# A change to a kernel

A Trainium2 kernel in raw Bass. Each change is traced through the code before it is run; then its result is given, and at the end why.

## The kernel

This version passes the check below. Parts that the changes do not touch are left out, as marked.

~~~python
import concourse.bass as bass
from concourse import mybir
from contextlib import ExitStack
F32 = mybir.dt.float32
BF16 = mybir.dt.bfloat16
F16 = mybir.dt.float16
I32 = mybir.dt.int32
I16 = mybir.dt.int16
ALU = mybir.AluOpType
ACT = mybir.ActivationFunctionType
AX = mybir.AxisListType
N = 3125
NT = 25
NP = 3136
NL = N - 24 * 128
E = 100000
NPC = NP + 12
CH = 128
NC = 782
EP = NC * CH
W = 4
WS = 2
LH = 795
NW = NP // W
NI = NC + NW - 1
NJ = 14
D = 96
# ... lines 28 to 34 stand in the diff
    def __init__(self, sem):
        self.sem, self.n = sem, 0
    def up(self):
        self.n += 1
        return 1
class Kern:
    def __init__(self, nc, ctx):
        self.nc, self.ctx, self.sems = nc, ctx, {}
        self.own = {e: Count(self.S("step_" + e)) for e in "vapg"}
        self.PS = ctx.enter_context(nc.psum_tensor("PS", [128, 4096], F32))
    def S(self, name):
        if name not in self.sems:
            self.sems[name] = self.ctx.enter_context(self.nc.semaphore(name))
        return self.sems[name]
    def bank(self, i, n=1):
        return self.PS[:, 512 * i:512 * (i + n)]
    def sb(self, st, name, shape, dt):
        return st.enter_context(self.nc.sbuf_tensor(name, shape, dt))
def meet(e, K, k):
    e.sem_inc(K.S("meet"), 1)
    e.wait_ge(K.S("meet"), 5 * k)
def bcast_in(ap, n, m):
    return ap.unsqueeze(2).to_broadcast([ap.shape[0], n, m])
def bcast_out(ap, n, m):
    return ap.unsqueeze(1).to_broadcast([ap.shape[0], n, m])
def tiles(g):
    return min(4, NT - 4 * g)
def gsl(d_, g):
    return d_[:, 384 * g:384 * g + 96 * tiles(g)]
def fl(ap):
    return ap.rearrange("p t d -> p (t d)")
GI = 5
SETS = 80
SET = 4 * GI
BLOCK = 6 * SET
SLOTS = NJ * BLOCK
PRESENT = [g for g in range(4 * SETS) if GI * (g // 2) < (LH, NI - LH)[g % 2]]
INDEX = {g: i for i, g in enumerate(PRESENT)}
DEEP = 2
RING = 4
HIGH_AT = {3 if j == 1 else 6 * (j - 1) + 1: j for j in range(1, NJ)}
TURN_AT = {4 if j == 1 else 6 * (j - 1) + 3: j for j in range(1, NJ)}
# ... lines 77 to 86 stand in the diff
def before(g):
    return sum(1 for p in PRESENT if p < g)
def alloc_build(K, st):
    sb = K.sb
    K.iotaM = sb(st, "iotaM", [128, 25 * W], I16)
    K.iotaX = sb(st, "iotaX", [128, 128], I16)
    K.KL = sb(st, "KL", [128, RING, 2, BLOCK, 2], I16)
    K.GS = sb(st, "GS", [128, 2, CH], I32)
    K.GD = sb(st, "GD", [128, 2, CH], I32)
    K.dl = sb(st, "dl", [128, CH], F32)
    K.over = sb(st, "over", [128, CH], F32)
    K.under = sb(st, "under", [128, CH], F32)
    K.hi = sb(st, "hi", [128, 2, CH], I32)
    K.key = sb(st, "key", [128, CH], F32)
    K.va = sb(st, "va", [128, CH], F32)
    K.lo = sb(st, "lo", [128, 2, CH], F32)
    K.wI = [sb(st, "wI%d" % h, [b - a, BLOCK], I32) for h, (a, b) in enumerate(PARTS)]
    K.turnW = sb(st, "turnW", [BLOCK, BLOCK], F32)
    K.bankA = sb(st, "bankA", [7, 4], F32)
    K.ct_at = K.nc.lookup_mloc(K.CT).addr
    K.win = sb(st, "win", [BLOCK, NJ], F32)
    K.cI = sb(st, "cI", [BLOCK, NJ], I32)
    K.i4 = sb(st, "i4", [BLOCK, NJ], F32)
    K.jI = sb(st, "jI", [BLOCK, NJ], I32)
    K.row0 = sb(st, "row0", [1, BLOCK], F32)
    K.col0 = sb(st, "col0", [BLOCK, 1], F32)
    K.zf = sb(st, "zf", [128, 1], F32)
    K.onef = sb(st, "onef", [1, 1], F32)
    K.oneh = sb(st, "oneh", [128, 1], F16)
    K.lw = sb(st, "lw", [128, 7], I32)
    K.le = sb(st, "le", [128, 7], F32)
    K.cc = sb(st, "cc", [128, 7], I32)
    K.oneS = sb(st, "oneS", [128, DEEP, SET, 128], F16)
    K.mov = sb(st, "mov", [128, DEEP, SET, 25 * W], F16)
    K.cs = sb(st, "cs", [128, 4], F32)
    with ExitStack() as st2:
        K.iotaS = sb(st2, "iotaS", [128, SLOTS], I16)
# ... lines 124 to 134 stand in the diff
ZG1, ZG2 = 3500, 10500
ZV = ZG2 + 4500
ZA = ZV + 18500
def build_gpsimd(g, K):
    S, own = K.S, K.own["g"]
    g.iota(K.jI[:, :], [[12 * 4 * GI, NJ]], base=0, channel_multiplier=0).then_inc(S("iota"), 1)
    g.iota(K.cc[:, :], [[128, 7]], base=0, channel_multiplier=1).then_inc(S("iota"), 1)
    g.iota(K.iotaS[:, 0:BLOCK], [[GI, 12], [LH, 2], [1, GI]], base=0, channel_multiplier=0,
           allow_small_or_imprecise_dtypes=True).then_inc(S("iota"), 1)
    g.memset(K.identf[:, :], 0.0).then_inc(own.sem, own.up())
    g.wait_ge(own.sem, own.n)
    g.affine_select(out=K.identf[:, :], in_=K.identf[:, :], compare_op=ALU.not_equal, fill=1.0, base=0,
                    pattern=[[-1, 128]], channel_multiplier=1).then_inc(S("identf"), 1)
    g.wait_ge(S("identf"), 1)
    g.tensor_copy(K.identb[:, :], K.identf[:, :]).then_inc(S("identb"), 1)
    g.iota(K.iotaX[:, :], [[1, 128]], base=0, channel_multiplier=0,
           allow_small_or_imprecise_dtypes=True).then_inc(S("iota"), 1)
    g.iota(K.iotaM[:, :], [[1, 25 * W]], base=1, channel_multiplier=0,
           allow_small_or_imprecise_dtypes=True).then_inc(S("iota"), 1)
    g.iota(K.iotaS[:, BLOCK:SLOTS], [[GI, 12 * (NJ - 1)], [LH, 2], [1, GI]], base=GI * 12, channel_multiplier=0,
           allow_small_or_imprecise_dtypes=True).then_inc(S("iota"), 1)
    def gather(j):
        g.indirect_dma_start(out=K.GS[0:BLOCK, j % 2, :], out_offset=None, in_=K.srcp,
                             in_offset=bass.IndirectOffsetOnAxis(ap=K.cI[:, j:j + 1], axis=0)
                             ).then_inc(S("gs_in%d" % (j % 2)), 16)
        g.indirect_dma_start(out=K.GD[0:BLOCK, j % 2, :], out_offset=None, in_=K.dstp,
                             in_offset=bass.IndirectOffsetOnAxis(ap=K.cI[:, j:j + 1], axis=0)
                             ).then_inc(S("gd_in%d" % (j % 2)), 16)
    def keys(j):
        p = slice(0, BLOCK)
        g.wait_ge(S("gd_in%d" % (j % 2)), 16 * (j // 2 + 1))
        g.tensor_scalar(K.dl[p, :], K.GD[p, j % 2, :], K.win[:, j:j + 1], 1.0, ALU.subtract, ALU.add).then_inc(own.sem, own.up())
        g.wait_ge(own.sem, own.n)
        g.tensor_scalar(K.over[p, :], K.dl[p, :], 1.0, None, ALU.is_ge).then_inc(own.sem, own.up())
        g.tensor_scalar(K.under[p, :], K.dl[p, :], float(W), None, ALU.is_le).then_inc(own.sem, own.up())
        g.wait_ge(S("hi"), j + 1)
        g.tensor_scalar(K.key[p, :], K.hi[p, j % 2, :], 1.0, None, ALU.mult).then_inc(own.sem, own.up())
        g.wait_ge(own.sem, own.n)
        g.tensor_tensor(K.key[p, :], K.dl[p, :], K.key[p, :], ALU.add).then_inc(own.sem, own.up())
        g.tensor_tensor(K.over[p, :], K.over[p, :], K.under[p, :], ALU.mult).then_inc(own.sem, own.up())
        g.wait_ge(own.sem, own.n)
        if j:
            g.wait_ge(S("key_turned"), j)
        g.tensor_tensor(K.va[p, :], K.over[p, :], K.key[p, :], ALU.mult).then_inc(S("key"), 1)
    g.wait_ge(S("slot_w"), 1)
    gather(0)
    g.memset(K.CTf[:, 0:ZG1], 0.0).then_inc(S("zero"), 1)
    keys(0)
    g.wait_ge(S("slot_w"), 2)
    gather(1)
    g.memset(K.CTf[:, ZG1:ZG2], 0.0).then_inc(S("zero"), 1)
    for j in range(1, NJ):
        if j + 1 < NJ:
            if j + 1 == PARTS[2][0]:
                g.wait_ge(S("slot_w"), 3)
            g.wait_ge(S("key"), j)
            g.wait_ge(S("lo"), j)
            gather(j + 1)
        keys(j)
    g.wait_ge(S("key"), NJ)
    g.wait_ge(S("lo"), NJ)
def build_sync(q, K):
    S = K.S
    ends = K.dstp[:, CH - 1:CH]
    q.dma_start(K.lw[:, 0:6], ends[0:768, :].rearrange("(t p) s -> p (t s)", p=128),
                allow_slow_non_contiguous=True).then_inc(S("lw_in"), 16)
# ... lines 201 to 213 stand in the diff
    q.wait_ge(S("gs_out"), 16)
# ... lines 215 to 311 stand in the diff
    step = own.sem
    v.memset(K.lw[:, 6:7], 32000).then_inc(S("lw_set"), 1)
    v.memset(K.zf[:, :], 0.0).then_inc(S("zf"), 1)
    v.memset(K.onef[:, :], 1.0)
    for q in range(4):
        v.memset(K.bankA[:, q:q + 1], float(PSUM_AT + BANK_BYTES * q))
    v.memset(K.oneh[:, :], 1.0).then_inc(step, own.up())
    v.wait_ge(S("iota"), 3)
    v.tensor_scalar(K.row0[:, :], K.iotaS[0:1, 0:BLOCK], float(W), None, ALU.mult).then_inc(step, own.up())
    K.row0_at = own.n
    v.wait_ge(S("item0"), 1)
    v.tensor_copy(K.col0[:, :], K.bank(5)[0:BLOCK, 0:1]).then_inc(step, own.up())
    v.wait_ge(step, own.n)
    v.tensor_scalar(K.i4[:, :], K.jI[:, :], K.col0[:, 0:1], None, ALU.add).then_inc(step, own.up())
    v.wait_ge(S("lw_in"), 32)
    v.tensor_scalar(K.lw[:, :], K.lw[:, :], WS, None, ALU.logical_shift_right).then_inc(step, own.up())
    v.wait_ge(step, own.n)
    v.tensor_scalar(K.le[:, :], K.lw[:, :], float(NW - 1), None, ALU.min).then_inc(step, own.up())
    v.wait_ge(step, own.n)
    v.tensor_tensor(K.le[:, :], K.le[:, :], K.cc[:, :], ALU.add).then_inc(step, own.up())
    v.wait_ge(step, own.n)
    def passes(h, t):
        a, b = PARTS[h]
        v.tensor_scalar(K.past[:, t, 0:BLOCK * (b - a)], K.iotaS[:, BLOCK * a:BLOCK * b], K.le[:, t:t + 1], None, ALU.is_gt
                        ).then_inc(S("past"), 1)
    def slots(h):
        a, b = PARTS[h]
        cols, ps = slice(a, b), K.bank(4)[0:BLOCK, a:b]
        v.wait_ge(S("passed"), h + 1)
        v.scalar_tensor_tensor(out=K.win[:, cols], in0=ps, scalar=-float(W), in1=K.i4[:, cols], op0=ALU.mult, op1=ALU.add
                               ).then_inc(step, own.up())
        v.wait_ge(step, own.n)
        v.tensor_scalar(K.cI[:, cols], ps, float(NC - 1), None, ALU.min).then_inc(S("slot_w"), 1)
    def table(h):
        n = PARTS[h][1] - PARTS[h][0]
        v.wait_ge(S("windows"), h + 1)
        ps = K.bank(4)[0:n, 128:128 + BLOCK].rearrange("r (s q k) -> r s q k", q=4, k=GI)
        words = K.wI[h][:, :].rearrange("r (s w) -> r s w", w=SET)
        v.tensor_scalar(words[:, :, 0:4], ps[:, :, :, 0], float(K.ct_at), None, ALU.add).then_inc(step, own.up())
        banks = K.bankA[0:n, :].unsqueeze(1).unsqueeze(3).to_broadcast([n, BLOCK // SET, 4, GI - 1])
        v.tensor_tensor(words[:, :, 4:SET].rearrange("r s (q k) -> r s q k", q=4), ps[:, :, :, 1:GI], banks, ALU.add
                        ).then_inc(S("reg_set"), 1)
    for t in range(7):
        passes(0, t)
    v.wait_ge(S("identf"), 1)
    ident = K.identf[0:BLOCK, 0:BLOCK]
# ... lines 358 to 360 left out
    v.tensor_tensor(K.turnW[:, :].rearrange("p (m k) -> p m k", k=GI)[:, :, 1:GI],
                    ident.rearrange("p (m k) -> p m k", k=GI)[:, :, 1:GI], first, ALU.subtract).then_inc(step, own.up())
    v.wait_ge(step, own.n)
    rest = K.turnW[:, :].rearrange("p (m k) -> p m k", k=GI)[:, :, 1:GI]
    v.tensor_scalar(rest, rest, 4.0, None, ALU.mult).then_inc(step, own.up())
    slots(0)
    v.wait_ge(S("iota"), 6)
    v.wait_ge(S("passed"), 1)
    for t in range(7):
        passes(1, t)
    def one_hots(out, iota, key, n):
        v_in = iota.rearrange("p (c two) -> p c two", two=2).unsqueeze(1).to_broadcast([128, SET, n // 2, 2])
        k_in = key.unsqueeze(2).to_broadcast([128, SET, n // 2, 2])
        return v.tensor_tensor(out.rearrange("p e (c two) -> p e c two", two=2), v_in, k_in, ALU.is_equal)
    def high(j):
        p = slice(0, BLOCK)
        v.wait_ge(S("gs_in%d" % (j % 2)), 16 * (j // 2 + 1))
        if j >= 2:
            v.wait_ge(S("key"), j - 1)
            v.wait_ge(S("key_turned"), j - 1)
        v.tensor_scalar(K.hi[p, j % 2, :], K.GS[p, j % 2, :], 7, 2, ALU.logical_shift_right, ALU.logical_shift_left
                        ).then_inc(S("hi"), 1)
        v.wait_ge(S("hi"), j + 1)
        v.scalar_tensor_tensor(out=K.lo[p, j % 2, :], in0=K.hi[p, j % 2, :], scalar=-32.0, in1=K.GS[p, j % 2, :],
                               op0=ALU.mult, op1=ALU.add).then_inc(S("lo"), 1)
    high(0)
    slots(1)
    v.memset(K.CTf[:, ZG2:ZV], 0.0).then_inc(S("zero"), 1)
    table(0)
    soft = softmax_pieces(v, K)
    for s in range(SETS):
        j, o = s // 6, SET * (s % 6)
        v.wait_ge(S("items"), j + 1)
        if s >= DEEP:
            v.wait_ge(S("counted"), before(4 * (s - DEEP) + 4))
        one_hots(K.oneS[:, s % DEEP, :, :], K.iotaX[:, :], K.KL[:, j % RING, 1, o:o + SET, :], 128)
        one_hots(K.mov[:, s % DEEP, :, :], K.iotaM[:, :], K.KL[:, j % RING, 0, o:o + SET, :], 25 * W).then_inc(S("one_hot"), 1)
        if s == 0:
            table(1)
        if s in HIGH_AT:
            high(HIGH_AT[s])
        for t in PAST_AT.get(s, ()):
            passes(2, t)
# ... lines 404 to 410 stand in the diff
            next(soft)
    v.wait_ge(step, own.n)
def table_row(K, e, ety, s, at, low, top):
    j, o = s // 6, SET * (s % 6)
    h = 0 if j == 0 else 1 if j < PARTS[2][0] else 2
    r = j - PARTS[h][0]
    if s in (0, 6 * PARTS[1][0], 6 * PARTS[2][0]):
        e.wait_ge(K.S("reg_set"), h + 1)
    _, vals = K.nc.values_load_multi_w_load_instructions(
        K.wI[h][r:r + 1, o + at:o + at + 4], engines=[ety], min_val=low, max_val=top,
        skip_runtime_bounds_check_because="addresses made from a window's first destination by the staircase")
    return vals
def load_starts(K, e, ety, s):
    low, top = K.ct_at, K.ct_at + 2 * W * (NW - 3)
    return [(x.with_bounds(min_val=low, max_val=top, guaranteed_mod_val=0, out_of_modulus=2) - low) // 2
            for x in table_row(K, e, ety, s, 0, low, top)]
def load_inside(K, e, ety, g):
    low = PSUM_AT + BANK_BYTES * (g % 4)
    return [(x.with_bounds(min_val=low, max_val=low + 4 * REL_MAX, guaranteed_mod_val=0, out_of_modulus=4) - PSUM_AT) // 4
            for x in table_row(K, e, ety, g // 4, 4 + (GI - 1) * (g % 4), low, low + 4 * REL_MAX)]
def build_tensor(t, K):
    S, bank = K.S, K.bank
    t.wait_ge(K.own["v"].sem, K.row0_at)
    t.matmul(bank(5)[0:BLOCK, 0:1], K.row0[:, :], K.onef[:, :], start=True, stop=True).then_inc(S("item0"), 1)
    def sums(h):
        a, b = PARTS[h]
        for j in range(a, b):
            for t_ in range(7):
                if j == a:
                    t.wait_ge(S("past"), 7 * h + t_ + 1)
                m = t.matmul(bank(4)[0:BLOCK, j:j + 1], K.past[:, t_, BLOCK * (j - a):BLOCK * (j - a + 1)], K.oneh[:, :],
                             start=(t_ == 0), stop=(t_ == 6))
        m.then_inc(S("passed"), 1)
    def windows(h):
        a, b = PARTS[h]
        t.wait_ge(S("slot_w"), h + 1)
        if h:
            t.wait_ge(S("reg_set"), h)
        t.matmul(bank(4)[0:b - a, 128:128 + BLOCK], K.win[:, a:b], K.turnW[:, :], start=True, stop=True
                 ).then_inc(S("windows"), 1)
    def turn_items(j):
        t.wait_ge(S("key"), j + 1)
        if j:
            t.wait_ge(S("items"), j)
        t.transpose(bank(6)[:, 0:BLOCK], K.va[0:BLOCK, :], K.identf[0:BLOCK, 0:BLOCK])
        t.wait_ge(S("lo"), j + 1)
        t.transpose(bank(6)[:, BLOCK:2 * BLOCK], K.lo[0:BLOCK, j % 2, :], K.identf[0:BLOCK, 0:BLOCK]
                    ).then_inc(S("key_turned"), 1)
    def soft_turn(n, back):
        t.wait_ge(S("scan_v"), 2 * n + back + 1)
        if not back:
# ... lines 462 to 469 stand in the diff
    turn_items(0)
    windows(1)
    t.wait_ge(S("identb"), 1)
    t.wait_ge(S("zero"), 5)
    PE = mybir.EngineType.PE
    later = load_starts(K, t, PE, 0)
    inside = load_inside(K, t, PE, 0)
    for i, g in enumerate(PRESENT):
        s, o = g // 4, GI * (g % 4)
        after = PRESENT[i + 1] if g != PRESENT[-1] else None
        if g % 4 == 0:
            starts = later
            t.wait_ge(S("one_hot"), s + 1)
        ps = bank(g % 4)[:, 0:25 * GI * W].rearrange("p (a c) -> p a c", a=25)
        for k in range(GI):
            to = ps[:, :, 0:W] if k == 0 else bass.AP(K.PS, inside[k - 1], [[4096, 128], [GI * W, 25], [1, W]])
            t.matmul(to, K.oneS[:, s % DEEP, o + k, :], K.mov[:, s % DEEP, o + k, :].rearrange("p (a w) -> p a w", a=25),
                     start=(k == 0), stop=False, skip_group_check=True)
        inside = to = None
        if after is not None and after // 4 != s:
            later = None
            later = load_starts(K, t, PE, after // 4)
        if g >= 2:
            t.wait_ge(S("placed"), INDEX[g - 2] + 1)
        t.matmul(ps, K.identb[:, :], K.CT[:, :, bass.ds(starts[g % 4], GI * W)], start=False, stop=True, skip_group_check=True
                 ).then_inc(S("counted"), 1)
        if after is not None:
            inside = load_inside(K, t, PE, after)
        if after is None or after // 4 != s:
            if s == SUM_AT:
                sums(2)
            if s == SLOTS_AT:
                windows(2)
            if s in TURN_AT:
                turn_items(TURN_AT[s])
            if SOFT_AT.get(s) in SOFT_TURN:
                soft_turn(*SOFT_TURN[SOFT_AT[s]])
    t.wait_ge(S("counted"), len(PRESENT))
def build_scalar(a, K):
    S = K.S
    def keep_items(j):
        a.wait_ge(S("key_turned"), j + 1)
        if j >= RING:
            a.wait_ge(S("one_hot"), 6 * (j - RING) + 6)
        a.activation(K.KL[:, j % RING, :, :, :].rearrange("p k i two -> p (k i) two"),
                     bcast_in(K.bank(6)[:, 0:2 * BLOCK], 2 * BLOCK, 2), ACT.Copy).then_inc(S("items"), 1)
    a.wait_ge(S("zf"), 1)
    a.activation(K.CTf[:, ZV:ZA], K.zf[:, 0:1].to_broadcast([128, ZA - ZV]), ACT.Copy).then_inc(S("zero"), 1)
    keep_items(0)
    a.activation(K.CTf[:, ZA:ZT], K.zf[:, 0:1].to_broadcast([128, ZT - ZA]), ACT.Copy).then_inc(S("zero"), 1)
    a.wait_ge(S("zero"), 5)
    for i, g in enumerate(PRESENT):
        s = g // 4
        if g % 4 == 0:
            starts = load_starts(K, a, mybir.EngineType.Activation, s)
        a.wait_ge(S("counted"), i + 1)
        a.activation(K.CT[:, :, bass.ds(starts[g % 4], GI * W)],
                     K.bank(g % 4)[:, 0:25 * GI * W].rearrange("p (a c) -> p a c", a=25), ACT.Copy).then_inc(S("placed"), 1)
# ... lines 528 to 536 stand in the diff
    sb = K.sb
    K.X = sb(st, "X", [128, NT, D], F32)
    K.hb = sb(st, "hb", [128, NT, D], F32)
    K.hTb = sb(st, "hTb", [96, 2, 512], F32)
    K.wr = sb(st, "wr", [96, 2, 96], F32)
    K.wsq = sb(st, "wsq", [96, 2, 96], F32)
    K.wqk = sb(st, "wqk", [96, 2, 24, 4], F32)
    K.ones96 = sb(st, "ones96", [96, 128], F32)
    K.wv4 = sb(st, "wv4", [96, 96], F32)
    K.sc = sb(st, "sc", [128, 4, 2], F32)
    K.QH = sb(st, "QH", [96, 2, 2, 2, 512], F16)
    K.RD = sb(st, "RD", [128, 2, 512], F32)
    K.ones32 = sb(st, "ones32", [128, 32], F16)
    K.sel = sb(st, "sel", [128, 1], F32)
def width(b):
    return min(512, NP - 512 * b)
X_IN = ((0, 4), (4, 12), (12, NT))
def qk_bank(b, n):
    return ((1, 2), (7, 4))[b % 2][n]
def proj_gpsimd(g, K):
    S, own = K.S, K.own["g"]
    g.memset(K.tri[:, :], 1.0).then_inc(own.sem, own.up())
    g.wait_ge(own.sem, own.n)
    g.affine_select(out=K.tri[:, :], in_=K.tri[:, :], compare_op=ALU.is_ge, fill=0.0,
                    base=0, pattern=[[1, 128]], channel_multiplier=-1).then_inc(S("tri"), 1)
    g.wait_ge(S("tri"), 1)
    g.wait_ge(S("last_edge"), 1)
def proj_sync(q, K):
    S = K.S
    def x_in(i, a, b):
        q.dma_start(K.X[:, a:b, :], K.x[128 * a:128 * b, :].rearrange("(t p) d -> p t d", p=128)
                    ).then_inc(S("x_in%d" % i), 16)
    x_in(0, *X_IN[0])
    for n, w in enumerate((K.qW, K.kW)):
        q.dma_start(K.wr[:, n, :], w).then_inc(S("w_in"), 16)
    x_in(1, *X_IN[1])
    x_in(2, X_IN[2][0], NT - 1)
    q.wait_ge(S("x_pad"), 1)
    q.dma_start(K.X[0:NL, NT - 1, :], K.x[3072:N, :]).then_inc(S("x_in2"), 16)
    q.dma_start(K.wv4[:, :], K.vW).then_inc(S("wv4_in"), 16)
    q.dma_start(K.WL[0:96, 0, :], K.Wv).then_inc(S("wl_in"), 16)
    q.dma_start(K.WL[0:96, 1, :], K.W2).then_inc(S("wl_in"), 16)
    q.dma_start(K.WL[96:97, 0, :], K.bv.rearrange("(o d) -> o d", o=1)).then_inc(S("wl_in"), 16)
# ... lines 580 to 584 left out
    for b in range(7):
# ... lines 586 to 591 left out
        if b in (0, 4):
            lo, hi = (0, 12) if b == 0 else (12, NT)
            q.wait_ge(S("x1"), 3 if b == 0 else 7)
            q.dma_start(K.x1_d[:, 96 * lo:96 * hi], fl(K.X[:, lo:hi, :])).then_inc(S("x1_out"), 16)
# ... lines 596 to 598 left out
def proj_vector(v, K):
    S, own = K.S, K.own["v"]
    step = own.sem
    v.memset(K.X[:, NT - 1, :], 0.0).then_inc(S("x_pad"), 1)
# ... lines 603 to 605 left out
    v.tensor_reduce(K.sel[:, :], K.identf[:, 0:128:32], AX.X, ALU.add).then_inc(S("deg_set"), 1)
# ... lines 607 to 609 left out
    bits = [sc[:, i, :].bitcast(I32) for i in range(4)]
    def stats(i):
        v.wait_ge(S("x_in%d" % i), 32 if i == 2 else 16)
        for t in range(*X_IN[i]):
            v.bn_stats(K.bns[:, t, :], K.X[:, t, :]).then_inc(step, own.up())
# ... lines 615 to 620 left out
    def norm(b):
        sl = slice(4 * b, 4 * b + tiles(b))
        for t in range(4 * b, 4 * b + tiles(b)):
            c = v.tensor_scalar(K.hb[:, t, :], K.X[:, t, :], K.mv[:, t, 0:1], K.rs[:, 2, t:t + 1], ALU.subtract, ALU.mult)
        c.then_inc(S("h0"), 1)
        v.wait_ge(S("h0"), b + 1)
        v.scalar_tensor_tensor(out=K.X[:, sl, :], in0=K.hb[:, sl, :], scalar=0.0, in1=K.X[:, sl, :], op0=ALU.max, op1=ALU.add
                               ).then_inc(S("x1"), 1)
    def scales():
        v.wait_ge(S("w_norm"), 1)
        v.tensor_reduce(sc[:, 0, :], K.bank(3)[:, 0:192].rearrange("p (n c) -> p n c", n=2), AX.X, ALU.max
# ... lines 632 to 635 left out
        v.reciprocal(sc[:, 1, :], sc[:, 0, :]).then_inc(step, own.up())
# ... lines 637 to 650 left out
        v.reciprocal(K.unsc, sc[:, 0, 0:1]).then_inc(step, own.up())
# ... lines 652 to 656 left out
    def last_edges():
# ... lines 658 to 661 left out
        v.memset(K.msk[:, :], 1.0).then_inc(step, own.up())
        v.wait_ge(step, own.n)
        v.tensor_tensor_scan(pf[:, 2, :], K.msk[:, :], pf[:, 1, :], 0.0, ALU.mult, ALU.add).then_inc(step, own.up())
        v.wait_ge(step, own.n)
        v.tensor_tensor(pf[:, 2, :], pf[:, 2, :], pf[:, 1, :], ALU.subtract).then_inc(step, own.up())
# ... lines 667 to 669 left out
        v.tensor_scalar(pf[:, 2, :], pf[:, 2, :], 1.0, 0.0, ALU.subtract, ALU.max).then_inc(step, own.up())
        v.wait_ge(step, own.n)
        v.tensor_copy(K.endI[:, :], pf[:, 2, :]).then_inc(S("last_edge"), 1)
        v.tensor_scalar(K.msk[:, :], K.degd, 0.0, None, ALU.is_gt).then_inc(step, own.up())
    def low(b):
        wb = width(b)
        for n in range(2):
            v.wait_ge(S("q_high"), 2 * b + n + 1)
            v.tensor_tensor(K.QH[:, b % 2, n, 1, 0:wb], K.bank(qk_bank(b, n))[0:96, 0:wb], K.QH[:, b % 2, n, 0, 0:wb],
                            ALU.subtract).then_inc(S("q_low"), 1)
# ... lines 680 to 687 left out
    v.reciprocal(K.rs[:, 2, :], K.rs[:, 1, :]).then_inc(step, own.up())
# ... lines 689 to 701 left out
def proj_scalar(a, K):
    S = K.S
    def rows(b):
# ... lines 705 to 725 left out
    rows(0)
    rows(1)
    rows(2)
    a.wait_ge(S("ln0_var"), 1)
    a.activation(K.rs[:, 1, :], K.rs[:, 0, :], ACT.Sqrt).then_inc(S("ln0_std"), 1)
    rows(3)
    rows(4)
    rows(5)
    h_copy(0)
    rows(6)
# ... lines 736 to 742 left out
    a.activation(K.small[:, 140:141], K.identf[:, 0:1], ACT.Exp)
def proj_tensor(t, K):
    S, bank = K.S, K.bank
    def turn(b):
# ... lines 747 to 751 left out
        for i in range(tiles(b)):
            m = t.transpose(bank((0, 3)[b % 2])[0:96, 128 * i:128 * i + 128], K.hb[:, 4 * b + i, :], K.identf[:, :])
# ... lines 754 to 815 left out
    sb = K.sb
    K.Eb = sb(st, "Eb", [128, NE_, 4, 512], F32)
    K.accS = sb(st, "accS", [128, 512], F32)
    K.xb = sb(st, "xb", [128, 1, 4, D], F32)
    K.rec = K.small[:, 104:136].rearrange("p (k c) -> p k c", k=2)
    K.Qb = sb(st, "Qb", [96, 2, 4, 512], F16)
    K.Kb = sb(st, "Kb", [96, NK, 4, 128], F16)
    K.cntv = [K.bank(5).bitcast(F16)[:, 0:512], K.bank(6).bitcast(F16)[:, 0:512]]
    K.accT = K.accS[:, 0:384].rearrange("p (i c) -> p i c", c=24)
# ... lines 825 to 827 left out
def q_pieces(b):
    c, end = 128 * B0[b], min(128 * (B0[b] + BN[b]), NP)
    while c < end:
        w = min(end, 512 * (c // 512) + 512) - c
        yield c, w
        c += w
def q_loaded(b):
    return 16 * sum(len(list(q_pieces(i))) for i in range(b % 2, b + 1, 2))
def attn_gpsimd(g, K):
    S = K.S
# ... lines 838 to 849 left out
def gamma(g, K, t):
    i = sum(t >= b for a, b in X_IN)
    g.indirect_dma_start(out=K.gG[:, t:t + 1], out_offset=None, in_=K.gs_d,
# ... lines 853 to 855 left out
    S = K.S
# ... lines 857 to 894 left out
def attn_tensor(p, K):
    S, bank = K.S, K.bank
# ... lines 897 to 924 left out
    def turn_sums(b):
# ... lines 926 to 928 left out
        for i in range(BN[b]):
            m = p.transpose(bank(7)[:, 128 * i:128 * i + 128], K.accS[:, 128 * i:128 * i + 128], K.identf[:, :])
# ... lines 931 to 948 left out
def attn_scalar(a, K):
    S = K.S
    a.wait_ge(S("attn_set"), 1)
    for it in range(len(ITS)):
        b, t, wb, na, r = dims(it)
        for k in range(2):
# ... lines 955 to 959 left out
            a.activation(e, ps, ACT.Exp, scale=K.unsc[0:r, :]).then_inc(S("score_exp"), 1)
    a.wait_ge(S("score_exp"), 2 * len(ITS))
    a.activation(K.small[:, 140:141], K.identf[:, 0:1], ACT.Sqrt)
def attn_vector(v, K):
    S, own = K.S, K.own["v"]
    step = own.sem
# ... lines 966 to 984 left out
    def add_result(b):
# ... lines 986 to 991 left out
        v.reciprocal(K.rec[:, 1, 0:k], K.rec[:, 0, 0:k]).then_inc(step, own.up())
# ... lines 993 to 1011 left out
    sb = K.sb
    K.A = sb(st, "A", [128, NT, D], F32)
    K.H0 = sb(st, "hs0", [128, 3 * NT * D // 2], F32)
    K.HP = [K.H0[:, 0:NT * D].bitcast(F16).rearrange("p (t k d) -> p t k d", k=2, d=D), sb(st, "hs1", [128, NT, 2, D], F16)]
    K.tops = sb(st, "tops", [128, NG + 1], F32)
    K.peak = sb(st, "peak", [128, 2], F32)
    K.rise = sb(st, "rise", [1, 8], F32)
    K.up = sb(st, "up", [128, 2, 2], F32)
    K.row1 = sb(st, "row1", [1, 128], F32)
    K.TR = sb(st, "TR", [128, 4, D], F32)
    K.SG = sb(st, "SG", [128, 2, 4, D], F32)
    K.B = sb(st, "B", [128, NT, D], F32)
    K.ndis = K.small[:, 25:75].rearrange("p (k t) -> p k t", k=2)
    H0 = K.H0
    off = 2 * NT * D // 2
    K.HT = H0[0:97, off:off + 512]
# ... lines 1028 to 1032 left out
    K.GC = carve(4 * 297, 97).rearrange("p (k c) -> p k c", k=4)
    K.FW = carve(3 * 99, 96).rearrange("p (k c) -> p k c", k=3)
    K.WR = carve(2 * 96, 96).rearrange("p (k c) -> p k c", k=2)
    K.WT = carve(3 * 97, 96).rearrange("p (k c) -> p k c", k=3)
    K.AB = carve(3, 97)
    K.TG = carve(2 * 2 * 384).rearrange("p (k s t d) -> p k s t d", k=2, s=2, d=D)
# ... lines 1039 to 1049 left out
    S = K.S
# ... lines 1051 to 1076 left out
    S = K.S
# ... lines 1078 to 1083 left out
def prop_tensor(p, K):
    S, bank = K.S, K.bank
    def linear(c, src, n):
# ... lines 1087 to 1089 left out
        for i in range(n):
            m = p.transpose(bank(6)[0:96, 128 * i:128 * i + 128], src[:, i, :], K.identf[:, :])
# ... lines 1092 to 1129 left out
    def weights(m):
        if 1 <= m <= NPAIR:
# ... lines 1132 to 1135 left out
            p.transpose(bank(6)[0:96, 0:96], K.WR[:, n % 2, :], K.identf[0:96, 0:96]).then_inc(S("w_turned"), 1)
# ... lines 1137 to 1162 left out
    def turn_peaks(k):
        p.wait_ge(S("peaks"), k)
        for i in range(2 if k == 1 else 1):
            m = p.transpose(bank(6)[0:1, 128 * i:128 * i + 128], K.peak[:, i:i + 1], K.identf[:, :])
# ... lines 1167 to 1183 left out
    S = K.S
# ... lines 1185 to 1204 left out
        if t in L2_AT:
            kind, g = L2_AT[t]
            if kind == "mm":
                lin_copy(NG + g, tiles(g))
            elif kind == "add":
                std("ln3", g + 1, g % 2, g)
    for m in range(1, NPAIR + 2):
        if m <= NPAIR:
            n = m - 1
            a.wait_ge(S("w_turned"), n + 1)
            if n >= 3:
                a.wait_ge(S("w_joined"), n - 2)
            a.activation(K.WT[:, n % 3, 0:96], K.bank(6)[0:96, 0:96], ACT.Copy).then_inc(S("wt_kept"), 1)
        if m >= 2:
            n = m - 2
            i, k = PAIRS[n]
            r = 97 if k == 0 else 96
            a.wait_ge(S("w_joined"), n + 1)
            a.activation(K.GC[0:r, k, 99 * i:99 * i + 99], K.bank(7)[0:r, 0:99], ACT.Copy).then_inc(S("gc_kept"), 1)
def prop_vector(v, K):
    S, own = K.S, K.own["v"]
    step = own.sem
    A, B, SG, TR, dis = K.A, K.B, K.SG, K.TR, K.dis
    pf = K.rs
    v.memset(K.row1[:, :], 1.0)
    v.memset(K.HT[96:97, :], 1.0).then_inc(S("lin_set"), 1)
    def degrees():
        v.wait_ge(S("src_deg"), 1)
        v.tensor_reduce(K.degs, K.bank(FIRST - 1)[:, 0:NT * SRC_W].rearrange("p (a w) -> p a w", w=SRC_W), AX.X, ALU.add
                        ).then_inc(S("src_kept"), 1)
        v.wait_ge(S("src_kept"), 1)
        v.wait_ge(S("h2"), 7)
        v.tensor_scalar(pf[:, 0, :], K.degs, 1.0, None, ALU.max).then_inc(S("deg_max"), 1)
        v.wait_ge(S("deg_std"), 1)
        v.reciprocal(pf[:, 2, :], pf[:, 1, :])
        v.tensor_scalar(pf[:, 0, :], K.degs, 0.0, None, ALU.is_gt).then_inc(step, own.up())
        v.wait_ge(step, own.n)
        v.tensor_tensor(dis, pf[:, 2, :], pf[:, 0, :], ALU.mult).then_inc(step, own.up())
        v.wait_ge(step, own.n)
        v.tensor_tensor(pf[:, 0, :], dis, K.degd, ALU.mult).then_inc(step, own.up())
        v.tensor_reduce(K.peak[:, 1:2], dis, AX.X, ALU.max).then_inc(step, own.up())
        v.wait_ge(step, own.n)
        v.tensor_reduce(K.peak[:, 0:1], pf[:, 0, :], AX.X, ALU.max).then_inc(S("peaks"), 1)
# ... lines 1248 to 1254 stand in the diff
        for i in range(n):
            v.bn_stats(K.bns[:, o + i, :], src[:, i, :]).then_inc(step, own.up())
        v.wait_ge(step, own.n)
        for i in range(n):
            v.bn_aggr(K.mv[:, o + i, :], K.bns[:, o + i, :]).then_inc(step, own.up())
        v.wait_ge(step, own.n)
        v.tensor_scalar(K.rs[:, 0, o:o + n], K.mv[:, o:o + n, 1], 1e-5, None, ALU.add).then_inc(S(var), 1)
    def ln_apply(src, dst, g, slot):
        n, o = tiles(g), 4 * slot
        v.reciprocal(K.rs[:, 2, o:o + n], K.rs[:, 1, o:o + n]).then_inc(step, own.up())
        v.wait_ge(step, own.n)
        for i in range(n):
            v.tensor_scalar(dst[:, i, :], src[:, i, :], K.mv[:, o + i, 0:1], K.rs[:, 2, o + i:o + i + 1],
                            ALU.subtract, ALU.mult).then_inc(step, own.up())
        v.wait_ge(step, own.n)
        return v.tensor_scalar(dst[:, 0:n, :], dst[:, 0:n, :], 0.0, None, ALU.max)
    def split(src, k, g):
        n = tiles(g)
        up = UP if k < 2 else K.up[:, k - 2, 0:1]
        o = [K.HP[k % 2][:, 4 * g:4 * g + n, i, :] for i in range(2)]
        v.tensor_scalar(o[0], src, up, None, ALU.mult).then_inc(step, own.up())
        v.wait_ge(step, own.n)
        v.scalar_tensor_tensor(out=o[1], in0=src, scalar=up, in1=o[0], op0=ALU.mult, op1=ALU.subtract
                               ).then_inc(S("split_" + FIRST_KEYS[k]), 1)
        v.wait_ge(S("split_" + FIRST_KEYS[k]), g + 1)
    def xs(g):
        return B[:, 4 * g:4 * g + tiles(g), :]
    def l1_a(g):
        if 4 * g in (a for a, b in X_IN):
            i = [a for a, b in X_IN].index(4 * g)
            v.wait_ge(S("x_in%d" % i), 48 if i == 2 else 32)
        ln_stats(xs(g), g, g % 2, "ln1_var")
    def l1_b(g):
        if g >= 2:
            v.wait_ge(S("lin_made"), g - 1)
        v.wait_ge(S("ln1_std"), g + 1)
        ln_apply(xs(g), SG[:, g % 2, :, :], g, g % 2).then_inc(S("h1"), 1)
    def l1_c(g):
        n = tiles(g)
        ps = K.bank(7)[:, 0:96 * n].rearrange("p (t d) -> p t d", d=D)
        if 4 * g in (a for a, b in X_IN):
            gamma_sums([a for a, b in X_IN].index(4 * g))
        v.wait_ge(S("lin_made"), g + 1)
        v.wait_ge(step, own.n)
        v.scalar_tensor_tensor(out=TR[:, 0:n, :], in0=ps, scalar=0.0, in1=bcast_in(K.S1[:, 4 * g:4 * g + n], n, D),
# ... lines 1300 to 1319 left out
    def prop_out(dst, k, t):
        r = min(128, NP - 128 * t)
        v.wait_ge(S("propped"), 25 * k + t + 1)
        v.tensor_reduce(dst[0:r, :], K.bank(t % FIRST)[0:r, 0:2 * D].rearrange("p (k d) -> p d k", d=D), AX.X, ALU.add
# ... lines 1324 to 1365 left out
    def first_term(g):
# ... lines 1367 to 1372 left out
        v.tensor_reduce(K.tops[:, g:g + 1], SG[:, g % 2, 0:n, :].rearrange("p t d -> p (t d)"), AX.X, ALU.min).then_inc(step, own.up())
        split(SG[:, g % 2, 0:n, :], 2, g)
    def peak_row(k):
        r, bits = K.rise, K.rise[:, :].bitcast(I32)
        v.wait_ge(S("peaks_turned"), k)
        if k == 1:
            v.tensor_reduce(r[:, 0:2], K.bank(6)[0:1, 0:256].rearrange("p (k c) -> p k c", k=2), AX.X, ALU.max
# ... lines 1380 to 1384 left out
        else:
            v.tensor_reduce(r[:, 3:4], K.bank(6)[0:1, 0:128], AX.X, ALU.min).then_inc(step, own.up())
# ... lines 1387 to 1399 left out
        v.tensor_scalar(bits[:, 7:8], bits[:, 3:4], 14.0, None, ALU.subtract).then_inc(step, own.up())
# ... lines 1401 to 1406 left out
    def later_term(k, out, g):
# ... lines 1408 to 1413 left out
        c = v.tensor_tensor(out[:, sl, :], SG[:, s, 0:n, :], out[:, sl, :], ALU.subtract)
# ... lines 1415 to 1430 left out
    v.tensor_reduce(K.peak[:, 0:1], K.tops[:, 0:NG], AX.X, ALU.min).then_inc(S("peaks"), 1)
# ... lines 1432 to 1454 left out
def nodes(g):
    return slice(128 * MIX[g][0], min(128 * sum(MIX[g]), N))
# ... lines 1457 to 1462 left out
    K.O5 = carve(NT * 297).rearrange("p (t c) -> p t c", c=297)
    K.TT = carve(3 * 512, 97).rearrange("p (s c) -> p s c", s=3)
    K.LG = carve(NT * 3).rearrange("p (t c) -> p t c", c=3)
    K.LM = carve(NT)
    K.PR = carve(2 * 4 * D).rearrange("p (k t c) -> p k t c", k=2, t=4)
    K.HH = carve(NT * D).rearrange("p (t c) -> p t c", c=D)
    K.X3 = carve(NT * D).rearrange("p (t c) -> p t c", c=D)
    K.HC = carve(128 * NT, 96)
    K.BS = carve(len(MIX) * 6, 96).rearrange("p (g c) -> p g c", c=6)
    K.MV = carve(8, 96)
    K.GB = carve(2, 96)
    K.warm = carve(1)
def last_sync(q, K):
    S = K.S
    q.wait_ge(S("propped"), 100)
    for i, src in enumerate((K.gamma, K.beta)):
        q.dma_start(K.GB[:, i:i + 1], src.rearrange("(d o) -> d o", o=1)).then_inc(S("gb_in"), 16)
# ... lines 1480 to 1492 left out
    S = K.S
# ... lines 1494 to 1500 left out
def last_tensor(p, K):
    S, bank = K.S, K.bank
    def turn(t):
# ... lines 1504 to 1510 left out
        for k, src in enumerate((K.TG[:, 0, g % 2, t % 4, :], K.TG[:, 1, g % 2, t % 4, :], K.A[:, t, :], K.B[:, t, :])):
            m = p.transpose(bank((1, 2, 0)[s])[0:96, 128 * k:128 * k + 128], src, K.identf[:, :])
# ... lines 1513 to 1527 left out
    def columns(g):
# ... lines 1529 to 1532 left out
        for i in range(n):
            m = p.transpose(bank((5, 7)[g % 2])[0:96, 128 * i:128 * i + 128], K.HH[:, a + i, :], K.identf[:, :])
        m.then_inc(S("columns"), 1)
    def back(g):
# ... lines 1537 to 1543 left out
        for i in range(n):
            m = p.transpose(bank((0, 1, 2, 3, 4, 6, 0)[g])[:, 96 * i:96 * i + 96], K.HC[:, 128 * (a + i):128 * (a + i) + 128],
                            K.identf[0:96, 0:96])
# ... lines 1547 to 1558 left out
def last_scalar(a, K):
    S = K.S
# ... lines 1561 to 1571 left out
    def exponentials(g):
# ... lines 1573 to 1575 left out
        a.activation(lg, lg, ACT.Exp).then_inc(S("scale_exp"), 1)
    a.activation(K.warm, K.identf[:, 0:1], ACT.Exp)
# ... lines 1578 to 1586 left out
    a.activation(K.warm, K.identf[:, 0:1], ACT.Sqrt)
# ... lines 1588 to 1596 left out
def last_vector(v, K):
    S, own = K.S, K.own["v"]
    step = own.sem
# ... lines 1600 to 1602 left out
    def mix(g):
# ... lines 1604 to 1607 left out
        v.tensor_reduce(lg, Ov[:, sl, :, 96:99].rearrange("p t i c -> p t c i"), AX.X, ALU.add).then_inc(step, own.up())
        v.wait_ge(step, own.n)
        v.tensor_reduce(lm, lg, AX.X, ALU.max).then_inc(step, own.up())
        v.wait_ge(step, own.n)
        v.tensor_tensor(lg, lg, bcast_in(lm, n, 3), ALU.subtract).then_inc(S("less_top"), 1)
        v.wait_ge(S("scale_exp"), g + 1)
        v.tensor_reduce(lm, lg, AX.X, ALU.add).then_inc(step, own.up())
        v.wait_ge(step, own.n)
        v.reciprocal(lm, lm).then_inc(step, own.up())
# ... lines 1617 to 1648 left out
    v.reciprocal(MV[:, 7:8], MV[:, 3:4]).then_inc(step, own.up())
# ... lines 1650 to 1659 left out
def gnn_kernel(nc, x, srcp, dstp, ewp, qW, kW, vW, Wv, bv, W2, b2, w2, bb2, w3, bb3, w4, bb4,
               attn_w, attn_b, fus_w, fus_b, gamma, beta, out):
    with ExitStack() as ctx:
        K = Kern(nc, ctx)
        K.x, K.srcp, K.dstp, K.ewp, K.qW, K.kW, K.vW = x, srcp, dstp, ewp, qW, kW, vW
        K.Wv, K.bv, K.W2, K.b2, K.w2, K.bb2, K.w3, K.bb3, K.w4, K.bb4 = Wv, bv, W2, b2, w2, bb2, w3, bb3, w4, bb4
        K.attn_w, K.attn_b, K.fus_w, K.fus_b, K.gamma, K.beta, K.out = attn_w, attn_b, fus_w, fus_b, gamma, beta, out
        def dram(name, *shape, dt=F32):
            return nc.dram_tensor(name, shape, dt, kind="Internal").ap()
        K.gs_d = dram("gs_d", EP, 1)
        K.x1_d, K.t0_d, K.t1_d, K.x3_d = (dram(n + "_d", 128, NT * D) for n in ("x1", "t0", "t1", "x3"))
        K.qd, K.kd = dram("qd", 7, 4, 24, 4, 512, dt=F16), dram("kd", 7, 4, 24, 4, 512, dt=F16)
        K.CT = K.sb(ctx, "CT", [128, NT, NPC], F16)
        K.identb = K.sb(ctx, "identb", [128, 128], F16)
        K.identf = K.sb(ctx, "identf", [128, 128], F32)
        K.small = K.sb(ctx, "small", [128, 160], F32)
        K.degs, K.degd, K.S1, K.dis = (K.small[:, 25 * i:25 * i + 25] for i in range(4))
        K.endI = K.degs.bitcast(I32)
        K.of = K.small[:, 102:103]
        K.unsc = K.small[:, 103:104]
        with ExitStack() as st:
            alloc_build(K, st)
        K.gG = K.sb(ctx, "gG", [128, NT], F32)
        K.msk = K.sb(ctx, "msk", [128, NT], F32)
        K.bns = K.sb(ctx, "bns", [128, NT, 6], F32)
        K.mv = K.sb(ctx, "mv", [128, NT, 2], F32)
        K.WL = K.sb(ctx, "WL", [97, 2, D], F32)
        K.rs = K.sb(ctx, "rs", [128, 3, NT], F32)
# ... lines 1688 to 1747 left out
_ARGS = ["x", "src", "dst", "edge_weight", "L0_gnn_qW", "L0_gnn_kW", "L0_gnn_vW", "L1_gnn_Wv", "L1_gnn_bv",
         "L2_gnn_W", "L2_gnn_b", "L3_gnn_w2", "L3_gnn_b2", "L3_gnn_w3", "L3_gnn_b3", "L3_gnn_w4", "L3_gnn_b4",
         "L3_gnn_attn_w", "L3_gnn_attn_b", "L3_gnn_fus_w", "L3_gnn_fus_b", "L3_gnn_bn_gamma", "L3_gnn_bn_beta"]
def kernel(**inputs):
# ... lines 1752 to 1757 left out
    for name in _ARGS:
# ... lines 1759 to 1761 left out
        if name in ("src", "dst", "edge_weight"):
            pad = _np.full((EP - E,), 4095 if name == "dst" else 0, a.dtype)
# ... lines 1764 to 1772 left out
~~~

## The check

Each version is built for the chip and then run in the instruction-level simulator with its race detector on. The run must end, and the outputs must be finite and agree with the reference within bounds. A version can fail by a data race, a semaphore race, a deadlock, NaN or inf, wrong values, a read of memory that it has not written, or a refusal by the build. The simulator fills memory that was never written with NaN and refuses most reads of bytes that still belong to an earlier tile. The race detector takes semaphore waits and drains, with what follows from them, as order. Queue order serves between TensorE's matmuls and transposes, except in the row-tile case below; on another engine it does not order a compute instruction's write after an earlier compute instruction's read, whatever the distance. It also counts as data races, when nothing orders them, two engines on one PSUM bank and 32-partition quadrant, reads included; two matmuls from different row tiles of one tiling mode into one bank and quadrant; and two Pool instructions in which different Q7 cores both read or both write the same 16 partitions, the cores being counted from each operand's start partition. A wait on an engine's compute instruction covers its earlier compute instructions. Most reads of SBUF or PSUM bytes last written under another tensor's name are refused, padding included.

## Change 1, to the kernel above

~~~diff
--- before.py
+++ after.py
@@ -28,7 +28,7 @@
 J = EP // 128
 NG = 7
 FIRST = 6
-BIG = 3.0e38
+BIG = 1.0e38
 EHI = 22026.465794806718
 ELO = 4.5399929762484854e-05
 class Count:
@@ -77,10 +77,10 @@
 PARTS = ((0, 1), (1, 8), (8, NJ))
 PAST_AT = {0: (0, 1, 2, 3), 1: (4, 5, 6)}
 SUM_AT, SLOTS_AT, TABLE_AT = 2, 5, 7
-SOFT_GAPS = (1, 1, 1, 3, 3, 1, 1, 1, 3, 3, 1, 3, 1, 3, 3, 1, 1, 1, 3, 3, 1, 1, 1, 1, 3, 3, 1)
-SOFT_AT = {16 + sum(SOFT_GAPS[:k]): k for k in range(len(SOFT_GAPS))}
-SOFT_TURN = {3: (0, 0), 4: (0, 1), 8: (1, 0), 9: (1, 1), 13: (2, 0), 14: (2, 1), 18: (3, 0), 19: (3, 1), 24: (4, 0),
-             25: (4, 1)}
+SOFT_GAPS = (1, 1, 1, 3, 3, 1, 1, 1, 3, 1, 3, 3, 1)
+SOFT_AT = {18 + sum(SOFT_GAPS[:k]): k for k in range(len(SOFT_GAPS))}
+SOFT_TURN = {3: (0, 0), 4: (0, 1), 10: (1, 0), 11: (1, 1)}
+SOFT_EXP = 8
 PSUM_AT = 0x2000000
 BANK_BYTES = 2048
 REL_MAX = (GI - 1) * W
@@ -124,11 +124,9 @@
         K.past = sb(st2, "past", [128, 7, 7 * BLOCK], F16)
     K.wv = sb(st, "wv", [128, J], F32)
     K.sp = sb(st, "sp", [128, J], BF16)
-    K.sn = sb(st, "sn", [128, J], BF16)
     K.A1 = sb(st, "A1", [128, J], F32)
     K.A2 = sb(st, "A2", [128, J], F32)
     K.A3 = sb(st, "A3", [128, J], F32)
-    K.ie = sb(st, "ie", [128, J], BF16)
     K.rows = sb(st, "rows", [1, 400], F32)
     K.CTf = K.CT[:, :, :].rearrange("p a d -> p (a d)").bitcast(F32)
 ZT = NT * NPC // 2
@@ -201,13 +199,11 @@
     q.wait_ge(S("lw_set"), 1)
     q.dma_start(K.lw[0:NC - 1 - 768, 6:7], ends[768:NC - 1, :], allow_slow_non_contiguous=True).then_inc(S("lw_in"), 16)
     dflat = K.dstp.rearrange("c s -> (c s)")
-    dc, dn, prev = K.A1[:, :].bitcast(I32), K.A2[:, :].bitcast(I32), K.A3[:, :].bitcast(I32)
-    q.wait_ge(S("soft_pad"), 2)
+    dc, prev = K.A1[:, :].bitcast(I32), K.A3[:, :].bitcast(I32)
+    q.wait_ge(S("soft_pad"), 1)
     q.dma_start(dc[:, :], dflat.rearrange("(p j) -> p j", p=128)).then_inc(S("edges_in"), 16)
     q.dma_start(prev[1:128, :], dflat[J - 1:J - 1 + 127 * J].rearrange("(p j) -> p j", p=127)).then_inc(S("edges_in"), 16)
     q.dma_start(prev[0:1, 1:J], dflat[0:J - 1].rearrange("(p j) -> p j", p=1)).then_inc(S("edges_in"), 16)
-    q.dma_start(dn[0:127, :], dflat[1:1 + 127 * J].rearrange("(p j) -> p j", p=127)).then_inc(S("edges_in"), 16)
-    q.dma_start(dn[127:128, 0:J - 1], dflat[127 * J + 1:EP].rearrange("(p j) -> p j", p=1)).then_inc(S("edges_in"), 16)
     q.dma_start(K.wv[:, :], K.ewp.rearrange("(p j) -> p j", p=128)).then_inc(S("edges_in"), 16)
     q.wait_ge(S("soft_done"), 1)
     q.dma_start(K.gs_d.rearrange("(p j) o -> p (j o)", p=128), K.A2[:, :]).then_inc(S("gs_out"), 16)
@@ -215,97 +211,60 @@
 def softmax_pieces(v, K):
     S, own = K.S, K.own["v"]
     step = own.sem
-    dc, dn, prev = K.A1[:, :].bitcast(I32), K.A2[:, :].bitcast(I32), K.A3[:, :].bitcast(I32)
-    wv, sp, sn, A1, A2, A3, ie, cs, rows = K.wv, K.sp, K.sn, K.A1, K.A2, K.A3, K.ie, K.cs, K.rows
-    def turned(t, rev):
-        return t[:, ::-1] if rev else t[:, :]
-    def scan_a(d0, data, op0, op1, neutral, rev):
-        v.wait_ge(step, own.n)
-        v.tensor_tensor_scan(turned(A2, rev), turned(d0, rev), turned(data, rev), neutral, op0, op1).then_inc(step, own.up())
-    def scan_b(d0, rev):
-        end = 0 if rev else J - 1
-        v.tensor_reduce(cs[:, 1:2], d0[:, :], AX.X, ALU.min)
-        v.wait_ge(step, own.n)
-        v.tensor_copy(cs[:, 0:1], A2[:, end:end + 1]).then_inc(S("scan_v"), 1)
-    def scan_c(n, op0, op1, neutral, rev):
+    dc, prev = K.A1[:, :].bitcast(I32), K.A3[:, :].bitcast(I32)
+    wv, sp, A1, A2, A3, cs, rows = K.wv, K.sp, K.A1, K.A2, K.A3, K.cs, K.rows
+    def scan(d0, data, op0, op1, start):
+        v.wait_ge(step, own.n)
+        return v.tensor_tensor_scan(A2[:, :], d0[:, :], data[:, :], start, op0, op1)
+    def row_scan(n, op0, op1, neutral):
         v.wait_ge(S("scan_p"), 2 * n + 1)
         v.tensor_copy(rows[:, 0:256], K.bank(7)[0:1, 0:256]).then_inc(step, own.up())
         v.memset(rows[:, 256:386], neutral).then_inc(step, own.up())
         v.wait_ge(step, own.n)
-        if rev:
-            v.tensor_tensor_scan(rows[:, 256:384][:, ::-1], rows[:, 128:256][:, ::-1], rows[:, 0:128][:, ::-1],
-                                 neutral, op0, op1).then_inc(S("scan_v"), 1)
-        else:
-            v.tensor_tensor_scan(rows[:, 257:385], rows[:, 128:256], rows[:, 0:128], neutral, op0, op1
-                                 ).then_inc(S("scan_v"), 1)
-    def scan_e(n, d0, data, op0, op1, rev):
+        v.tensor_tensor_scan(rows[:, 257:385], rows[:, 128:256], rows[:, 0:128], neutral, op0, op1
+                             ).then_inc(S("scan_v"), 1)
+    def carry(n):
         v.wait_ge(S("scan_p"), 2 * n + 2)
         v.tensor_copy(cs[:, 2:3], K.bank(7)[:, 256:257]).then_inc(step, own.up())
-        v.wait_ge(step, own.n)
-        return v.tensor_tensor_scan(turned(A2, rev), turned(d0, rev), turned(data, rev), cs[:, 2:3], op0, op1)
-    v.wait_ge(S("edges_in"), 6 * 16)
+    v.wait_ge(S("edges_in"), 4 * 16)
     v.tensor_tensor(sp[:, :], dc, prev, ALU.is_equal).then_inc(step, own.up())
-    v.tensor_tensor(sn[:, :], dc, dn, ALU.is_equal).then_inc(step, own.up())
     yield
     v.wait_ge(step, own.n)
-    v.tensor_scalar(ie[:, :], sn[:, :], -1.0, 1.0, ALU.mult, ALU.add).then_inc(step, own.up())
     v.tensor_scalar(A1[:, :], sp[:, :], 1.0, BIG, ALU.subtract, ALU.mult).then_inc(step, own.up())
     yield
-    scan_a(A1, wv, ALU.add, ALU.max, -BIG, False)
+    scan(A1, wv, ALU.add, ALU.max, -BIG).then_inc(step, own.up())
     yield
-    scan_b(A1, False)
+    v.tensor_reduce(cs[:, 1:2], A1[:, :], AX.X, ALU.min).then_inc(step, own.up())
+    v.wait_ge(step, own.n)
+    v.tensor_copy(cs[:, 0:1], A2[:, J - 1:J]).then_inc(S("scan_v"), 1)
     yield
-    scan_c(0, ALU.add, ALU.max, -BIG, False)
+    row_scan(0, ALU.add, ALU.max, -BIG)
     yield
-    scan_e(0, A1, wv, ALU.add, ALU.max, False).then_inc(step, own.up())
+    carry(0)
+    scan(A1, wv, ALU.add, ALU.max, cs[:, 2:3]).then_inc(step, own.up())
     yield
     v.wait_ge(step, own.n)
-    v.tensor_tensor(A3[:, :], A2[:, :], ie[:, :], ALU.mult).then_inc(step, own.up())
+    v.tensor_tensor(A3[:, 1:J], A1[:, 1:J], A2[:, 0:J - 1], ALU.add).then_inc(step, own.up())
+    v.tensor_tensor(A3[:, 0:1], A1[:, 0:1], cs[:, 2:3], ALU.add).then_inc(step, own.up())
     yield
-    scan_a(sn, A3, ALU.mult, ALU.add, 0.0, True)
+    v.wait_ge(step, own.n)
+    v.tensor_tensor(A3[:, :], A3[:, :], A2[:, :], ALU.subtract).then_inc(S("less_max"), 1)
+    v.scalar_tensor_tensor(out=cs[:, 1:2], in0=cs[:, 1:2], scalar=cs[:, 2:3], in1=A2[:, J - 1:J],
+                           op0=ALU.add, op1=ALU.subtract).then_inc(S("less_max"), 1)
     yield
-    scan_b(sn, True)
-    yield
-    scan_c(1, ALU.mult, ALU.add, 0.0, True)
-    yield
-    scan_e(1, sn, A3, ALU.mult, ALU.add, True).then_inc(step, own.up())
-    yield
-    v.wait_ge(step, own.n)
     v.tensor_tensor(A1[:, :], wv[:, :], A2[:, :], ALU.subtract).then_inc(S("less_max"), 1)
     yield
-    v.wait_ge(S("edge_exp"), 1)
-    scan_a(sp, wv, ALU.mult, ALU.add, 0.0, False)
+    v.wait_ge(S("less_max"), 3)
+    v.wait_ge(S("edge_exp"), 3)
+    scan(A3, A1, ALU.mult, ALU.add, 0.0).then_inc(step, own.up())
     yield
-    scan_b(sp, False)
+    v.wait_ge(step, own.n)
+    v.tensor_copy(cs[:, 0:1], A2[:, J - 1:J]).then_inc(S("scan_v"), 1)
     yield
-    scan_c(2, ALU.mult, ALU.add, 0.0, False)
+    row_scan(1, ALU.mult, ALU.add, 0.0)
     yield
-    scan_e(2, sp, wv, ALU.mult, ALU.add, False).then_inc(step, own.up())
-    yield
-    v.wait_ge(step, own.n)
-    v.tensor_tensor(A3[:, :], A2[:, :], ie[:, :], ALU.mult).then_inc(step, own.up())
-    yield
-    scan_a(sn, A3, ALU.mult, ALU.add, 0.0, True)
-    yield
-    scan_b(sn, True)
-    yield
-    scan_c(3, ALU.mult, ALU.add, 0.0, True)
-    yield
-    scan_e(3, sn, A3, ALU.mult, ALU.add, True).then_inc(step, own.up())
-    yield
-    v.wait_ge(step, own.n)
-    v.reciprocal(A1[:, :], A2[:, :]).then_inc(step, own.up())
-    yield
-    v.wait_ge(step, own.n)
-    v.tensor_tensor(A3[:, :], wv[:, :], A1[:, :], ALU.mult).then_inc(step, own.up())
-    yield
-    scan_a(sp, A3, ALU.mult, ALU.add, 0.0, False)
-    yield
-    scan_b(sp, False)
-    yield
-    scan_c(4, ALU.mult, ALU.add, 0.0, False)
-    yield
-    scan_e(4, sp, A3, ALU.mult, ALU.add, False).then_inc(S("soft_done"), 1)
+    carry(1)
+    scan(A3, A1, ALU.mult, ALU.add, cs[:, 2:3]).then_inc(S("soft_done"), 1)
     yield
 def build_vector(v, K):
     S, own = K.S, K.own["v"]
@@ -404,7 +363,6 @@
         if s == SLOTS_AT:
             slots(2)
             v.memset(K.A3[:, 0:1].bitcast(I32), -1).then_inc(S("soft_pad"), 1)
-            v.memset(K.A2[:, J - 1:J].bitcast(I32), 9000).then_inc(S("soft_pad"), 1)
         if s == TABLE_AT:
             table(2)
         if s in SOFT_AT:
@@ -462,8 +420,7 @@
             t.transpose(bank(7)[0:1, 0:128], K.cs[:, 0:1], K.identf[:, :])
             t.transpose(bank(7)[0:1, 128:256], K.cs[:, 1:2], K.identf[:, :]).then_inc(S("scan_p"), 1)
         else:
-            src = K.rows[:, 257:385] if n in (1, 3) else K.rows[:, 256:384]
-            t.transpose(bank(7)[:, 256:257], src, K.identf[0:1, 0:1]).then_inc(S("scan_p"), 1)
+            t.transpose(bank(7)[:, 256:257], K.rows[:, 256:384], K.identf[0:1, 0:1]).then_inc(S("scan_p"), 1)
     sums(0)
     windows(0)
     sums(1)
@@ -528,9 +485,11 @@
         if g == PRESENT[-1] or s != PRESENT[i + 1] // 4:
             if s in TURN_AT:
                 keep_items(TURN_AT[s])
-            if SOFT_AT.get(s) == 11:
-                a.wait_ge(S("less_max"), 1)
-                a.activation(K.wv[:, :], K.A1[:, :], ACT.Exp).then_inc(S("edge_exp"), 1)
+            if SOFT_AT.get(s) == SOFT_EXP:
+                a.wait_ge(S("less_max"), 3)
+                a.activation(K.A3[:, :], K.A3[:, :], ACT.Exp).then_inc(S("edge_exp"), 1)
+                a.activation(K.cs[:, 1:2], K.cs[:, 1:2], ACT.Exp).then_inc(S("edge_exp"), 1)
+                a.activation(K.A1[:, :], K.A1[:, :], ACT.Exp).then_inc(S("edge_exp"), 1)
     a.wait_ge(S("placed"), len(PRESENT))
 TOP = float(2 ** 24)
 def alloc_proj(K, st):
@@ -1248,7 +1207,11 @@
     def gamma_sums(i):
         a, b = X_IN[i]
         v.wait_ge(S("gamma_in%d" % i), 16 * (b - a))
-        v.tensor_tensor(K.S1[:, a:b], K.gG[:, a:b], K.msk[:, a:b], ALU.mult).then_inc(step, own.up())
+        v.reciprocal(K.S1[:, a:b], K.gG[:, a:b]).then_inc(step, own.up())
+        v.wait_ge(step, own.n)
+        v.tensor_tensor(K.S1[:, a:b], K.S1[:, a:b], K.gG[:, a:b], ALU.mult).then_inc(step, own.up())
+        v.wait_ge(step, own.n)
+        v.tensor_tensor(K.S1[:, a:b], K.S1[:, a:b], K.msk[:, a:b], ALU.mult).then_inc(step, own.up())
     def ln_stats(src, g, slot, var):
         n, o = tiles(g), 4 * slot
         v.wait_ge(step, own.n)
~~~

### Trace

1. Hunks in the diff's order.
- `BIG` 3.0e38 → 1.0e38.
- Schedule: 13 `SOFT_GAPS`, base 18, `SOFT_TURN` at 3, 4, 10, 11, `SOFT_EXP = 8`.
- `alloc_build`: `sn` and `ie` go, so `A1`, `A2`, `A3`, `rows` move down.
- `build_sync`: `soft_pad` wait 2 → 1, two `dn` loads go, four `edges_in` DMAs remain.
- `softmax_pieces`: two forward scans with carried maximum and decay; semaphores `scan_v`, `scan_p`, `less_max`, `edge_exp`, `step`; bank 7, `cs`, `rows`.
- `build_vector`: the `A2` memset goes.
- `soft_turn`: source is always `rows[:, 256:384]`.
- `build_scalar`: three Exp activations.
- `gamma_sums`: reciprocal, multiply, mask on `S1`.

2. Piece count against schedule. Yields: 0 `sp`, 1 `A1`, 2 scan, 3 `cs`, 4 `row_scan(0)`, 5 `carry(0)`, 6 `A3` adds, 7 subtract, 8 `A1 = wv - A2`, 9 scan, 10 `cs[0]`, 11 `row_scan(1)`, 12 `carry(1)`. That is 13, equal to the gaps. Sets: 18, 19, 20, 21, 24, 27, 28, 29, 30, 33, 34, 37, 40, all below 80. `next(soft)` never runs off the end.

3. Can the handshakes deadlock? `scan_v` increments: piece 3 → 1, piece 4 → 2, piece 10 → 3, piece 11 → 4. TensorE waits `2 * n + back + 1`: 1 after set 21, 2 after 24, 3 after 34, 4 after 37. VectorE waits `scan_p` 1 in set 24, 2 in 27, 3 in 37, 4 in 40. Each TensorE turn ends an earlier set than the vector wait. A one-hot for set 24 needs only set 22 counted. ScalarE after set 30 waits `less_max` 3, given by pieces 7 (twice) and 8 in set 30, and VectorE wants `edge_exp` 3 in set 33. TensorE in set 31 may stall on `placed` until the Exps end, but those need only vector work of set 30, whose own one-hots need set 28. Set 37 also runs `high(7)`, needing `key_turned` 6, issued after set 27. No cycle closes.

4. Could a semaphore wait be met by the wrong increment? `less_max` comes from VectorE alone and is waited only at its total 3; `edge_exp` comes from ScalarE alone and is waited at 3. `edges_in` gets 4 × 16 and is waited at `4 * 16`, the total, so partial DMA counts cannot satisfy it. This agrees with what the Trainium skill says in its DMA page: only the full count means landed data.

5. Overlay of freed `iotaS` and `past`. `J` = 782. `wv` occupies relative 0–3128, `sp` to about 4,700, `A1` to about 7,830, `A2` to about 10,970, `A3` to about 14,100, `rows` to about 15,700; `past` ends near 15120. New bytes meet old readers, `rows` among them. Are those reads over? `soft_pad` follows `slots(2)`, which has `v.wait_ge(S("passed"), h + 1)` with h = 2, after TensorE's last `past` read; that chain covers the vector reads of `iotaS` too. Sync waits `soft_pad` 1 before any `edges_in` DMA. So one memset suffices.

6. Are first reads under their own name? `A1` is loaded whole; `A3` gets the memset in column 0 plus two loads, which together cover it; `wv` is loaded whole. `A2` is no longer loaded, but piece 2's scan writes every column before `A2[:, J - 1:J]` is read. `rows` 0:256 is copied and 256:386 memset before the row scan.

7. First pass, pieces 1 to 5. `A1` overwrites `dc` after `v.wait_ge(step, own.n)` covers the `sp` compare. `scan` starts with the same wait. Piece 3's reduce increments `step`, and the wait before the copy covers `A2` as well. `carry(0)` only increments `step`; is `cs[:, 2:3]` visible as a scalar in the scan? The Trainium skill, in its VectorE page, warns that a same-engine scalar is read stale without a semaphore. Here `scan` waits `step` at the new `own.n`, so it is ordered. That wait also covers piece 3's read of `A2` before the overwrite.

8. Pieces 6 to 9. Piece 6 waits, writes `A3` 1:J and 0:1, disjoint. Piece 7 waits, then subtracts `A2` in place, and builds `cs[:, 1:2]` from itself, `cs[:, 2:3]` and `A2`'s last column. TensorE's read of `cs[:, 1:2]` ended by `scan_p` 1. Piece 8 overwrites `A1`, last read in piece 6, covered by piece 7's wait. Piece 9 overwrites `A2`, read in pieces 7 and 8 that increment only `less_max`: would that be an open write after read? `v.wait_ge(S("less_max"), 3)` supplies it, and `edge_exp` 3 covers all three activations.

9. Pieces 10 to 12. Piece 10 waits `step` and writes `cs[:, 0:1]`; TensorE then waits `scan_v` 3, which follows VectorE's `edge_exp` wait, so the Exp'd `cs[:, 1:2]` is ordered too. `row_scan(1)` overwrites `rows` after `carry(0)` waited `scan_p` 2. Piece 12's overwrite of `A2` follows piece 10's unstepped read, but later `step` increments were waited on, covering it. Bank 7 alternates strictly: TensorE's write at `scan_v` 3 follows the vector copy of column 256.

10. Values. At a segment start `A1` = -1e38, else 0. First element: -1e38 + -1e38 = -2e38, finite; max with `wv` gives `wv`. With the former 3e38 that sum would overflow, so the new constant matters. Row scan: exclusive carry at `rows[256:384]`, partition 0 getting -1e38. `A3` = `A1` + m(j-1) - m(j), so Exp gives 0 at starts and decay at most 1 elsewhere. Partition 0's `A3[:, 0]` is about -2e38, Exp 0. The decay product over a partition telescopes to exp(carry - last max), which is `cs[:, 1:2]`; a boundary gives 0. The second scan is linear in its start, so carrying (product, local sum) is exact in form. No inf minus inf or 0·inf arises.

11. `gamma_sums`. Formerly the gathered value was the sum of softmax weights, 1 up to rounding. Now it is the running sum relative to its running maximum, at least about 1 at every edge. Reciprocal times itself gives about 1. Empty nodes: `endI` is `subtract 1.0` then `max 0.0`, so an existing edge with a positive value is gathered, and the mask gives 0 without NaN. The bounds of the gather, lines 853–855, are left out. Both new dependencies have `v.wait_ge(step, own.n)`, and `l1_c` waits `step` before using `S1`.

12. End of phase. The last scan increments `soft_done`; sync waits it before storing `A2`, then waits `gs_out`. Moved tensors only shrink the area. The last vector scan is behind later waits in sets 41 to 79, since `high` waits on its own `hi`. Hidden uses of `BIG`, `sn` or `ie` cannot be checked. The Exps' operands are SBUF fp32 from partition 0, and ScalarE takes [128, 782] and [128, 1] legally.

13. Weighing. No fault found. The riskiest new access is piece 9's overwrite of `A2` and its read of ScalarE's in-place results, closed by the waits on `less_max` 3 and `edge_exp` 3. Next is the -2e38 range, closed by `BIG = 1.0e38`. The forecast is a pass, with left-out lines as the remaining doubt.

Verdict before the run: it passes the check (chance of passing: 88 in 100).

### Result

The version passed the check. It also gave the right result on a Trainium2 chip.

## Why change 1 passed

A near version produced NaN or inf:

~~~text
NonfiniteError: A3 has 1 nonfinite elements, 0.0009990409207161126%
~~~

From that version to this one:

~~~diff
--- before.py
+++ after.py
@@ -29,5 +29,5 @@
 NG = 7
 FIRST = 6
-BIG = 3.0e38
+BIG = 1.0e38
 EHI = 22026.465794806718
 ELO = 4.5399929762484854e-05
~~~

The easiest place to break was partition 0, column 0 of `A3`. `prev` there is -1, so `sp` is 0 and `A1` is `-BIG`. The carry `cs[:, 2:3]` on partition 0 comes from `rows[:, 256:384]`, whose first element is the memset `neutral`, also `-BIG`. The new line `v.tensor_tensor(A3[:, 0:1], A1[:, 0:1], cs[:, 2:3], ALU.add)` stores their sum.

With 3.0e38 that is -6e38, beyond the fp32 limit of about 3.4e38, so -inf is written. With `BIG = 1.0e38` it is -2e38: finite, and Exp takes it to 0. Other segment starts add `-BIG` to an ordinary maximum and stay finite with either constant.

The near version's message fits this: one element of 128 × 782 = 100096 is 0.000999 percent, and only `BIG` differs. The message does not give the element's index; partition 0, column 0 follows from the code.

The earlier kernel could hold 3.0e38 because such a double sum arose only inside the scan, where `ALU.max` with a finite weight followed before anything was stored. The deciding rule is fp32 range in the code, with the message showing that the nonfinite value stored in `A3` is refused here. The orders around the three Exps are closed by the waits on `less_max` 3, on ScalarE and on VectorE, and by `v.wait_ge(S("edge_exp"), 3)`; the rest rest mainly on `step`, `scan_v` and `scan_p`.

The trace in hindsight. Step 10 decided it: it found the doubled sentinel, gave "about -2e38" for partition 0's `A3[:, 0]`, and said that 3e38 would overflow. Its overflow remark was attached to the scan's first element, where the following max hides it; the near run fails on the stored `A3` sum, which the same step also evaluates. 

Recounted: 13 yields and 13 gaps, sets 18 to 40, `past` ending at 3360 + 11760 = 15120 bytes, `rows` at about 15,700.

Step 11 left the gather's bounds open and step 12 left unseen uses of `BIG`, `sn` and `ie`; both rested on left-out lines. The pass settles these for the check, and the chip gave the right result.

To carry over. When a scan with a large negative sentinel is rewritten so that sentinel and carry are added and stored outside the scan, check that twice the sentinel still fits fp32, above all in the first partition, where the carry is the neutral value.
